# A change to a kernel

A Trainium2 kernel in raw Bass. Each change is traced through the code before it is run; then its result is given, and at the end why.

## The inputs

The reference program's inputs, by name, type and shape:

~~~text
x: float32 [16, 64, 128]
ctx_768: float32 [16, 64, 96]
L0_attn_Wq: float32 [128, 128]
L0_attn_bq: float32 [128]
L0_attn_Wk: float32 [128, 128]
L0_attn_bk: float32 [128]
L0_attn_Wv: float32 [128, 128]
L0_attn_bv: float32 [128]
L0_attn_Wo: float32 [128, 128]
L0_attn_bo: float32 [128]
L0_xattn_Wq: float32 [128, 512]
L0_xattn_Wk: float32 [96, 512]
L0_xattn_Wv: float32 [96, 512]
L0_xattn_Wo: float32 [512, 128]
L0_xattn_bo: float32 [128]
L0_ffn_gate_w: float32 [128, 8]
L0_ffn_exp_gate: float32 [8, 128, 176]
L0_ffn_exp_up: float32 [8, 128, 176]
L0_ffn_exp_down: float32 [8, 176, 128]
L0_ffn_sh_gate: float32 [2, 128, 176]
L0_ffn_sh_up: float32 [2, 128, 176]
L0_ffn_sh_down: float32 [2, 176, 128]
~~~

## The kernel

This version passes the check below. Parts that the changes do not touch are left out, as marked.

~~~python
from contextlib import ExitStack
import numpy as np
import concourse.bass as bass
from concourse import mybir
P = 128
B, S, D = 16, 64, 128
T = B * S
NT = T // P
HALF = T // 2
TPH = NT // 2
BPH = B // 2
H1, D1 = 16, 8
G, HG = 4, 4
H2, D2 = 8, 64
HP = H2 // 2
DC = 96
E, F, NSH = 8, 176, 2
# ... lines 18 to 20 left out
assert RT * P == E * F
EPS = 1e-5
SCALE1, SCALE2 = D1 ** -0.5, D2 ** -0.5
NU1, NU = 16, 24
# ... lines 25 to 34 stand in the diff
                  w_down, consts, rope, selector, out):
    f32, f16, i32 = mybir.dt.float32, mybir.dt.float16, mybir.dt.int32
    ALU, ACT, AX = mybir.AluOpType, mybir.ActivationFunctionType, mybir.AxisListType
    ctx = ExitStack()
    with ctx:
        def sb(name, shape, dt=f32):
            return ctx.enter_context(nc.sbuf_tensor(name, shape, dt))
        def sem(name):
            return ctx.enter_context(nc.semaphore(name))
        x_sb = sb("x_sb", [P, NT, D])
        xb_sb = sb("xb_sb", [P, NT, D])
        x2_sb = sb("x2_sb", [P, NT, D])
        x2b_sb = x_sb
# ... lines 48 to 56 stand in the diff
        rows_sb = sb("rows_sb", [P, 2, D])
        xwq_sb = sb("xwq_sb", [D, 2, H2 * D2], f16)
# ... lines 59 to 65 stand in the diff
        wg_sb = sb("wg_sb", [D, 2, FT], f16)
        wu_sb = sb("wu_sb", [D, 2, FT], f16)
        wd_sb = sb("wd_sb", [P, 2, KT * D], f16)
        consts_sb = sb("consts_sb", [P, D + HG + 2 + G + E * E])
        ident = consts_sb[:, 0:D]
        mask_h4 = consts_sb[:, D:D + HG]
        mask_h2 = consts_sb[:, D + HG:D + HG + 2]
        mask_g = consts_sb[:, D + HG + 2:D + HG + 2 + G]
        tri = consts_sb[:, D + HG + 2 + G:]
        rope_sb = sb("rope_sb", [D, 2, S])
# ... lines 76 to 97 stand in the diff
        st = sb("st", [P, TPH, 6])
        mv = sb("mv", [P, 2, TPH, 2])
        ve = sb("ve", [P, 2, TPH])
        rstd = sb("rstd", [P, 2, TPH])
        minus_half = sb("minus_half", [P, TPH])
# ... lines 103 to 117 left out
        raw = qG[:, :, :].rearrange("p g t -> p (g t)")
        attn_raw, xwq_raw = raw[:, 0:5 * D], raw[:, 5 * D:5 * D + CH]
        yT = qkr[:, HALF:]
        y_sb = x2_sb
# ... lines 122 to 137 stand in the diff
        act_c = sem("act_c")
        misc_full = [sem(f"misc_full{i}") for i in range(2)]
        misc_free = [sem(f"misc_free{i}") for i in range(2)]
        gw_split = sem("gw_split")
        kx_full, kx_free = sem("kx_full"), sem("kx_free")
        xn_ready = sem("xn_ready")
        var_ready = sem("var_ready")
# ... lines 145 to 151 stand in the diff
        e_ready = sem("e_ready")
        r_ready = sem("r_ready")
# ... lines 154 to 173 left out
        def misc(name):
            i = MISC.index(name)
            return i % 2, i // 2
        def misc_claim(pe, name):
            b, n = misc(name)
            if n:
                pe.wait_ge(misc_free[b], n)
            return bank[6 + b], misc_full[b]
        def misc_read(eng, name):
            b, n = misc(name)
            eng.wait_ge(misc_full[b], n + 1)
            return bank[6 + b], misc_free[b]
        def rows(k):
            return min(P, FT - k * P)
        CHUNKS = []
        for src, dst in ((w_gate, wg_sb), (w_up, wu_sb)):
            CHUNKS += [(src[:, c:min(c + CH, FT)], dst, D, slice(c, min(c + CH, FT))) for c in range(0, FT, CH)]
        for k in range(0, KT - 1, CH // D):
# ... lines 192 to 197 stand in the diff
            eng.wait_ge(chunk_in[c % 2], 16 * (c // 2 + 1))
        block = ctx.enter_context(nc.Block())
        @block.sync
# ... lines 201 to 211 stand in the diff
            load("xo", xwo_sb[:], xw_o)
# ... lines 213 to 222 stand in the diff
                    dst = dst.rearrange("p (k d) -> p k d", d=D)
                sp.dma_start(dst, src).then_inc(chunk_in[c % 2], 16)
            for hf in range(2):
                sp.wait_ge(y_ready, hf + 1)
                sp.dma_start(out[hf * HALF:(hf + 1) * HALF].rearrange("(n p) d -> p n d", p=P),
                             y_sb[:, hf * TPH:(hf + 1) * TPH, :]).then_inc(stored, 16)
# ... lines 229 to 236 stand in the diff
            def inverse_std(k):
                pool.wait_ge(var_ready, k + 1)
# ... lines 239 to 245 stand in the diff
                _, dst, r, cols = CHUNKS[c]
                pool.wait_ge(chunk_hi, c + 1)
                nc.gpsimd.tensor_tensor(dst[0:r, 1, cols], stage[c % 2][0:r, 0:cols.stop - cols.start],
                                        dst[0:r, 0, cols], ALU.subtract).then_inc(chunk_lo, 1)
# ... lines 250 to 254 left out
            def divide(u):
                pool.wait_ge(r_ready, u + 1)
                v = ex[:, u % NE, :].rearrange("p (c t) -> p c t", t=S)
                nc.gpsimd.tensor_tensor(v, v, rs[:, u % NE, :].unsqueeze(2).broadcast_to([P, BLK, S]),
                                        ALU.mult).then_inc(p_ready, 1)
            def x2_bias(hf):
                b, n = misc(f"wo_{hf}")
                pool.wait_ge(misc_free[b], n + 1)
# ... lines 263 to 284 stand in the diff
                if u == 19:
# ... lines 286 to 308 stand in the diff
            def chunk_float16(c):
                _, dst, r, cols = CHUNKS[c]
                landed(act, c)
                nc.scalar.copy(dst[0:r, 0, cols], stage[c % 2][0:r, 0:cols.stop - cols.start]).then_inc(chunk_hi, 1)
            def copy_xnT(stage, hf):
                ps, _ = misc_read(act, f"ln{stage}_{hf}")
# ... lines 315 to 321 stand in the diff
                        src = ps[b2 * S:(b2 + 1) * S, :].rearrange("p (n a h d) -> p n a h d", a=2, h=2, d=D1)[:, :, :, h2, :]
                        dst = VM[h2 * S:(h2 + 1) * S, b2, hf * TPH:(hf + 1) * TPH].rearrange(
                            "p n g a c -> p (n g) a c")
                        for a in range(2):
                            col = (2 * a + h2) * D1
                            ins = nc.scalar.copy(dst[:, :, a, col:col + D1], src[:, :, a, :])
                ins.then_inc(free, 1)
            def mask_qk(quad):
                act.wait_ge(rot_ready, quad + 1)
# ... lines 331 to 343 stand in the diff
                    act.wait_ge(t_full, u - NE + 1)
                nc.scalar.activation(ex[:, u % NE, :], sh[:, u % 2, :], ACT.Exp,
                                     scale=SCALE1 if u < NU1 else SCALE2).then_inc(e_ready, 1)
            def copy_t(u):
                act.wait_ge(t_full, u + 1)
                if u < NU1:
                    if u >= NPT:
                        act.wait_ge(pv_full, (u - NPT) // 4 + 1)
                    nc.scalar.copy(PT[:, u % NPT, :], tbank(u)[:, :]).then_inc(t_copied, 1)
                else:
                    if u == NU1:
                        act.wait_ge(zeroed, 3)
                    if u >= NU1 + 2:
                        act.wait_ge(pv_full, 4 + u - 2 - NU1 + 1)
                    src = tbank(u)[:, :].rearrange("p (c s) -> p c s", s=S)
                    for j in range(2):
                        r = slice(j * S, (j + 1) * S)
                        ins = nc.scalar.copy(PTx[r, u % 2, :, j, :], src[r])
                    ins.then_inc(t_copied, 1)
            def copy_cv(p):
                ps, free = misc_read(act, f"cv_{p}")
                for b2 in range(2):
                    for h2 in range(2):
                        src = ps[b2 * S:(b2 + 1) * S, :].rearrange("p (n h d) -> p n h d", h=2, d=D2)[:, :, h2, :]
                        ins = nc.scalar.copy(Vx[h2 * S:(h2 + 1) * S, 2 * p + b2, :, :], src)
# ... lines 369 to 382 stand in the diff
                    b, n = misc(f"xwo_{p - 2}")
                    act.wait_ge(misc_full[b], n + 1)
                nc.scalar.copy(OTx[:, p % 2, :, :].rearrange("p k s -> p (k s)"), pvb[:, :]).then_inc(pv_copied, 1)
# ... lines 386 to 396 left out
            def h_float16(u):
# ... lines 398 to 401 left out
                nc.scalar.copy(hs[0:r, u % 2, 0, :], hh[0:r, u % 2, :]).then_inc(h_hi, 1)
            def copy_yT(hf):
                act.wait_ge(down_done, KT * (hf + 1))
                if hf:
# ... lines 406 to 460 stand in the diff
                if u:
                    h_float16(u - 1)
                if u == 2:
                    copy_xnT(3, 1)
# ... lines 465 to 470 left out
        def _(dve):
            chain = [0]
            def link(ins):
                chain[0] += 1
                ins.then_inc(dve_c, 1)
                dve.wait_ge(dve_c, chain[0])
# ... lines 477 to 485 left out
            def normalise(k, src):
                hf = k % 2
                dve.wait_ge(rstd_ready, k + 1)
                if k >= 2:
                    b, n = misc(LN[k - 2])
                    dve.wait_ge(misc_full[b], n + 1)
                for n in range(TPH):
                    ins = nc.vector.tensor_scalar(xn_sb[:, hf, n, :], src[:, hf * TPH + n, :], mv[:, hf, n, 0:1],
                                                  rstd[:, hf, n:n + 1], ALU.subtract, ALU.mult)
                ins.then_inc(xn_ready, 1)
            def rest_xnT(k):
                tok = slice(k % 2 * HALF, (k % 2 + 1) * HALF)
                ps, free = misc_read(dve, LN[k])
                dve.wait_ge(xnT_hi, k + 1)
                nc.vector.tensor_tensor(xnT[:, 1, tok], ps[:, :], xnT[:, 0, tok], ALU.subtract).then_inc(free, 1)
            def rotate(quad):
                if quad == 0:
# ... lines 503 to 526 stand in the diff
                link(nc.vector.reduce_max(mx[:, u % 2, :], v, AX.X))
                if u >= 2:
                    dve.wait_ge(e_ready, u - 1)
                nc.vector.tensor_tensor(sh[:, u % 2, :].rearrange("p (c t) -> p c t", t=S), v,
                                        mx[:, u % 2, :].unsqueeze(2).broadcast_to([P, BLK, S]),
                                        ALU.subtract).then_inc(s_sub, 1)
            def sums(u):
                dve.wait_ge(e_ready, u + 1)
                if u >= NE:
                    dve.wait_ge(p_ready, u - NE + 1)
                link(nc.vector.reduce_sum(ls[:, u % NE, :], ex[:, u % NE, :].rearrange("p (c t) -> p c t", t=S), AX.X))
                nc.vector.reciprocal(rs[:, u % NE, :], ls[:, u % NE, :]).then_inc(r_ready, 1)
            def add_x2(hf):
                dve.wait_ge(xb_ready, 1)
                ps, free = misc_read(dve, f"wo_{hf}")
                tl = slice(hf * TPH, (hf + 1) * TPH)
                nc.vector.tensor_tensor(x2_sb[:, tl, :].rearrange("p n d -> p (n d)"), ps[:, :],
                                        xb_sb[:, tl, :].rearrange("p n d -> p (n d)"), ALU.add).then_inc(free, 1)
                b, n = misc(f"wo_{hf}")
                dve.wait_ge(misc_free[b], n + 1)
            def add_x3(p):
                if p in (0, TPH):
                    dve.wait_ge(xb_ready, 2 + p // TPH)
                ps, free = misc_read(dve, f"xwo_{p}")
# ... lines 551 to 556 left out
            def route(hf):
                ps, free = misc_read(dve, f"gate_{hf}")
                link(nc.vector.tensor_copy(lg[:].rearrange("p n e -> p (n e)"), ps[:, 0:TPH * E]))
                nc.vector.reduce_max(lm[:], ps[:, 0:TPH * E].rearrange("p (n e) -> p n e", e=E), AX.X).then_inc(free, 1)
                b, n = misc(f"gate_{hf}")
                dve.wait_ge(misc_free[b], n + 1)
# ... lines 563 to 578 left out
                if hf:
                    b, n = misc("wt_0")
                    dve.wait_ge(misc_full[b], n + 1)
                nc.vector.tensor_tensor(wte[:], wk[:], wrec[:].unsqueeze(2).broadcast_to([P, TPH, E]),
                                        ALU.mult).then_inc(wte_ready, 1)
# ... lines 584 to 590 stand in the diff
                nc.vector.tensor_tensor(wT[WLO:WLO + E, tok], ps[0:E, :], wT[0:E, tok], ALU.subtract).then_inc(free, 1)
                b, n = misc(f"wt_{hf}")
                dve.wait_ge(misc_free[b], n + 1)
            def hidden(u):
# ... lines 595 to 601 left out
                dst = hu[0:r, u % 2, :] if routed else hh[0:r, u % 2, :]
                nc.vector.tensor_tensor(dst, ubank(u)[0:r, :], sg[0:r, u % 2, :], ALU.mult).then_inc(hu_ready, 1)
                dve.wait_ge(hu_ready, u + 1)
                if routed:
                    dve.wait_ge(w_full, (u // KT) * RT + u % KT - (KT - RT) + 1)
                    nc.vector.tensor_tensor(hh[:, u % 2, :], wbank[:, :], hu[:, u % 2, :], ALU.mult).then_inc(h_ready, 1)
                else:
                    dve.sem_inc(h_ready, 1)
            def add_y(hf):
                ps, free = misc_read(dve, f"y_{hf}")
# ... lines 612 to 655 stand in the diff
                if j == 23:
                    statistics(4, x3_sb)
# ... lines 658 to 678 left out
        def _(pe):
            mm = nc.tensor.matmul
            claimed = [0]
            def claim(name):
                assert MISC[claimed[0]] == name, (MISC[claimed[0]], name)
                claimed[0] += 1
                return misc_claim(pe, name)
            def mm3(ps, w, x, start=True, stop=True):
                mm(ps, w[0], x[0], start=start, stop=False)
                mm(ps, w[0], x[1], start=False, stop=False)
                return mm(ps, w[1], x[0], start=False, stop=stop)
# ... lines 690 to 703 stand in the diff
                    pe.wait_ge(ld["cst"], 16)
                pe.wait_ge(xn_ready, 2 * (stage - 1) + hf + 1)
                for n in range(TPH):
                    ins = nc.tensor.transpose(ps[:, n * P:(n + 1) * P], xn_sb[:, hf, n, :], ident)
                ins.then_inc(full, 1)
            def xnT_wait(stage, hf):
                b, n = misc(f"ln{stage}_{hf}")
                pe.wait_ge(misc_free[b], n + 1)
            def queries_keys(quad):
                if quad == 0:
                    pe.wait_ge(aw_lo, 1)
                xnT_wait(1, quad // 2)
                for k, name in enumerate("qk"):
                    ps, full = claim(f"{name}_{quad}")
                    for i in range(2):
                        ins = mm3(ps[:, i * QT:(i + 1) * QT], [attn_w_sb[:, s, 2 * k + i, :] for s in range(2)],
                                  tokens(quad * QT, (quad + 1) * QT))
                    ins.then_inc(full, 1)
            def values(hf):
                xnT_wait(1, hf)
                ps, full = claim(f"v_{hf}")
                for n in range(TPH):
                    t = (hf * TPH + n) * P
                    ins = mm3(ps[:, n * P:(n + 1) * P], tokens(t, t + P), [attn_w_sb[:, s, 4, :] for s in range(2)])
                ins.then_inc(full, 1)
            def context_values(p):
# ... lines 730 to 743 stand in the diff
                            ins = mm(sbank(u)[b2 * S:(b2 + 1) * S, pp * HG * S:(pp + 1) * HG * S],
                                     qG[:, g, b * S:(b + 1) * S], kM[:, b].rearrange("p i t -> p (i t)"),
                                     start=True, stop=True)
                else:
                    p = u - NU1
                    if p % TPH == 0:
# ... lines 750 to 771 stand in the diff
                ins.then_inc(t_full, 1)
            def attend(quad):
                pe.wait_ge(t_copied, 4 * quad + 4)
                if quad % 2 == 0:
                    b, n = misc(f"v_{quad // 2}")
                    pe.wait_ge(misc_free[b], n + 1)
                if quad:
                    pe.wait_ge(pv_copied, quad)
                for pp in range(2):
                    for b2 in range(2):
                        tile = 2 * quad + pp
                        col = (2 * pp + b2) * S
                        for a in range(2):
                            for g in range(G):
                                ptg = PT[:, (4 * quad + g) % NPT, :].rearrange("p (c s) -> p c s", s=S)
                                ins = mm(pvb[32 * g:32 * (g + 1), col:col + S], VM[:, b2, tile, g, a, :],
                                         ptg[:, (2 * pp + a) * 2 + b2, :], start=(a == 0), stop=(a == 1),
                                         skip_group_check=True)
                ins.then_inc(pv_full, 1)
            def project_o(hf):
                ps, full = claim(f"wo_{hf}")
                pe.wait_ge(pv_copied, 2 * hf + 2)
                if hf == 0:
                    pe.wait_ge(ld["wo"], 16)
                for n in range(TPH):
                    t = (hf * TPH + n) * P
                    ins = mm(ps[:, n * P:(n + 1) * P], OT[:, t:t + P], wo_sb[:, :], start=True, stop=True)
                ins.then_inc(full, 1)
            def cross_queries(hf):
# ... lines 801 to 803 left out
                for hp in range(HP):
                    ps, full = claim(f"xq_{hf}_{hp}")
                    mm3(ps[:, :], [xwq_sb[:, s, hp * P:(hp + 1) * P] for s in range(2)],
                        tokens(hf * HALF, (hf + 1) * HALF)).then_inc(full, 1)
            def cross_attend(p):
# ... lines 809 to 818 stand in the diff
                        for c in range(2):
                            hp = 2 * j + c
                            ins = mm(o[c * S:(c + 1) * S, j, :, b2, :], Vx[:, 2 * p + b2, hp, :],
                                     PTx[:, u % 2, 2 * hp + b2, :, :], start=True, stop=True)
                ins.then_inc(pv_full, 1)
            def cross_project(p):
                if p == 0:
                    pe.wait_ge(ld["xo"], 16)
                ps, full = claim(f"xwo_{p}")
# ... lines 828 to 830 left out
                ins.then_inc(full, 1)
            def gate(hf):
                ps, full = claim(f"gate_{hf}")
# ... lines 834 to 839 left out
                ins.then_inc(full, 1)
            def transpose_w(hf):
                ps, full = claim(f"wt_{hf}")
# ... lines 843 to 862 left out
            def spread_w(u):
# ... lines 864 to 866 left out
                if u % KT == KT - RT:
                    b, n = misc(f"wt_{hf}")
                    pe.wait_ge(misc_free[b], n + 1)
                    if hf == 0:
                        pe.wait_ge(ld["sel"], 16)
# ... lines 872 to 885 left out
            def transpose_y(hf):
                ps, full = claim(f"y_{hf}")
                pe.wait_ge(yT_ready, hf + 1)
# ... lines 889 to 940 stand in the diff
            gate(0)
            cross_attend(NT - 1)
# ... lines 943 to 961 left out
def _tables():
# ... lines 963 to 965 left out
    mask_h4 = (row[:, None] // D1 % HG == np.arange(HG)).astype(f)
    mask_h2 = (row[:, None] // S == np.arange(2)).astype(f)
    mask_g = (row[:, None] // (HG * D1) == np.arange(G)).astype(f)
    tri = np.broadcast_to((np.arange(E)[None, :] < np.arange(E)[:, None]).astype(f).reshape(1, E * E), (P, E * E))
    consts = np.concatenate([ident, mask_h4, mask_h2, mask_g, tri], axis=1)
# ... lines 971 to 979 left out
def kernel(**inputs):
# ... lines 981 to 986 left out
    wq, wk, wv, wo = (a[f"L0_attn_W{n}"] for n in "qkvo")
    bq, bk, bv, bo = (a[f"L0_attn_b{n}"] for n in "qkvo")
    consts, rope, selector = _tables()
# ... lines 990 to 1011 left out
~~~

## The check

Each version is built for the chip and then run in the instruction-level simulator with its race detector on. The run must end, and the outputs must be finite and agree with the reference within bounds. A version can fail by a data race, a semaphore race, a deadlock, NaN or inf, wrong values, a read of memory that it has not written, or a refusal by the build. The simulator fills memory that was never written with NaN and refuses most reads of bytes that still belong to an earlier tile.

## Change 1, to the kernel above

~~~diff
--- before.py
+++ after.py
@@ -25,10 +25,11 @@
 BLK = 8
 WLO = 32
 ORDER = list(range(RT, KT)) + list(range(RT))
-MISC = (["ln1_0", "q_0", "k_0", "v_0", "q_1", "k_1", "ln1_1", "q_2", "k_2", "cv_0", "cv_1", "cv_2", "v_1", "cv_3",
-         "q_3", "k_3", "cv_4", "cv_5", "cv_6", "cv_7", "wo_0", "ln2_0"]
-        + [f"xq_0_{i}" for i in range(HP)] + ["wo_1", "ln2_1"] + [f"xq_1_{i}" for i in range(HP)]
-        + [f"xwo_{p}" for p in range(6)] + ["ln3_0", "gate_0", "xwo_6", "xwo_7"]
+MISC = (["ln1_0", "q_0", "k_0", "ln1_1", "q_1", "k_1", "v_0", "cv_0", "q_2", "k_2", "cv_1", "cv_2", "v_1", "cv_3",
+         "q_3", "k_3", "wo_0", "ln2_0", "kx_4"]
+        + [f"xq_0_{i}" for i in range(HP)] + ["kx_5", "wo_1", "kx_6", "kx_7", "cv_4", "ln2_1", "cv_5"]
+        + [f"xq_1_{i}" for i in range(HP)] + ["cv_6", "xwo_0", "cv_7"]
+        + [f"xwo_{p}" for p in range(1, 6)] + ["ln3_0", "gate_0", "xwo_6", "xwo_7"]
         + ["ln3_1", "wt_0", "gate_1", "wt_1", "y_0", "y_1"])
 LN = ["ln1_0", "ln1_1", "ln2_0", "ln2_1", "ln3_0", "ln3_1"]
 def decoder_layer(nc, x, ctxT, attn_w, attn_b, bias_rows, xw_q, xw_k, xw_v, xw_o, gate_w, w_gate, w_up,
@@ -48,9 +49,7 @@
         x3_sb = xb_sb
         xn_sb = sb("xn_sb", [P, 2, TPH, D])
         xnT = sb("xnT", [D, 2, T], f16)
-        ctxT_OT = sb("ctxT_OT", [P, T])
-        ctxT_sb = ctxT_OT[0:DC, :]
-        OT = ctxT_OT
+        ctxT_sb = sb("ctxT_sb", [P, T])
         attn_w_sb = sb("attn_w_sb", [D, 2, 5, D], f16)
         wo_sb = sb("wo_sb", [D, D])
         attn_b_sb = sb("attn_b_sb", [D, 5])
@@ -59,7 +58,7 @@
         CH = H2 * D2
         xwk_sb = sb("xwk_sb", [P, CH])
         xwv_sb = sb("xwv_sb", [P, CH])
-        stage = [xwk_sb, xwv_sb]
+        stage = [sb(f"stage{i}", [P, CH]) for i in range(2)]
         xwo_sb = sb("xwo_sb", [P, HP, D])
         gate_raw = sb("gate_raw", [D, E])
         gate_sb = sb("gate_sb", [D, 2, E], f16)
@@ -76,22 +75,22 @@
         sel_sb = sb("sel_sb", [P, RT * P], f16)
         QT = 4 * S
         t12 = sb("t12", [D, 2 * HALF])
-        t1, t2 = t12[:, 0:QT], t12[:, QT:2 * QT]
+        OT = t12
         qkr = sb("qkr", [D, 2 * HALF])
-        qr, kr = (qkr[:, i * HALF:(i + 1) * HALF].rearrange("p (r t) -> p r t", r=2) for i in range(2))
+        qr, kr = (qkr[:, :].rearrange("p (r k t) -> p r k t", r=2, k=2)[:, :, i, :] for i in range(2))
         qG = sb("qG", [D, G, T])
         kM = sb("kM", [D, B, HG, S])
         VM = sb("VM", [P, 2, NT, G, 2, 32])
         kxM = sb("kxM", [P, HP, B, 2, S])
         Vx = sb("Vx", [P, B, HP, D2])
-        qx = sb("qx", [P, HP, HALF])
+        qx = qG
         mx = sb("mx", [P, 2, BLK])
         NE = 4
         sh = sb("sh", [P, 2, BLK * S])
         ex = sb("ex", [P, NE, BLK * S])
         ls = sb("ls", [P, NE, BLK])
         rs = sb("rs", [P, NE, BLK])
-        NPT = 5
+        NPT = 7
         PT = sb("PT", [P, NPT, BLK * S])
         PTx = sb("PTx", [P, 2, BLK, 2, S])
         OTx = t12[:, 0:2 * HP * P].rearrange("p (r k s) -> p r k s", r=2, k=HP)
@@ -122,16 +121,18 @@
         bank = [ctx.enter_context(nc.psum_tensor(f"bank{i}", [P, 512], f32)) for i in range(8)]
         sbank = lambda u: bank[u % 3]
         tbank = lambda u: bank[3 + u % 2]
+        kxbank = lambda i: bank[3 + i % 3]
         pvb = bank[5]
         gbank = lambda u: bank[u % 2]
         ubank = lambda u: bank[2 + u % 2]
         wbank = bank[4]
-        ld = {n: sem(f"ld_{n}") for n in ("x", "ctx", "aw", "wo", "ab", "rows", "xq", "xk", "xv", "xo", "gw",
+        ld = {n: sem(f"ld_{n}") for n in ("x0", "x1", "ctx", "aw", "wo", "ab", "rows", "xq", "xk", "xv", "xo", "gw",
                                           "cst", "rope", "sel")}
         chunk_in = [sem(f"chunk_in{i}") for i in range(2)]
         chunk_hi = sem("chunk_hi")
         chunk_lo = sem("chunk_lo")
         aw_hi, aw_lo = sem("aw_hi"), sem("aw_lo")
+        padded = sem("padded")
         zeroed = sem("zeroed")
         dve_c = sem("dve_c")
         pool_c = sem("pool_c")
@@ -145,7 +146,8 @@
         rstd_ready = sem("rstd_ready")
         xnT_hi = sem("xnT_hi")
         rot_ready = sem("rot_ready")
-        masked = sem("masked")
+        q_masked = sem("q_masked")
+        k_masked = sem("k_masked")
         vm_ready = sem("vm_ready")
         s_full = sem("s_full")
         s_sub = sem("s_sub")
@@ -192,6 +194,8 @@
             n = min(CH // D, KT - 1 - k)
             CHUNKS.append((w_down[k * P:(k + n) * P].rearrange("(k p) d -> p k d", p=P), wd_sb, P,
                            slice(k * D, (k + n) * D)))
+        CHUNK_AT = [3, 4, 5, 6, 7, 8, 9, 18, 19, 20, 21, 22, 23]
+        assert len(CHUNK_AT) == len(CHUNKS) + 1
         last = FT - (KT - 1) * P
         CHUNKS.append((w_down[(KT - 1) * P:FT], wd_sb, last, slice((KT - 1) * D, KT * D)))
         def landed(eng, c):
@@ -201,11 +205,15 @@
         def _(sp):
             def load(name, dst, src):
                 sp.dma_start(dst, src).then_inc(ld[name], 16)
-            load("x", x_sb[:], x.rearrange("(n p) d -> p n d", p=P))
-            load("cst", consts_sb[:], consts)
+            def load_x(hf):
+                sp.dma_start(x_sb[:, hf * TPH:(hf + 1) * TPH, :],
+                             x[hf * HALF:(hf + 1) * HALF].rearrange("(n p) d -> p n d", p=P)).then_inc(ld[f"x{hf}"], 16)
+            load_x(0)
             load("aw", attn_raw, attn_w.rearrange("p k d -> p (k d)")[:, 0:5 * D])
-            load("ab", attn_b_sb[:], attn_b)
+            load_x(1)
+            load("xk", xwk_sb[0:DC, :], xw_k)
             load("rope", rope_sb[:], rope)
+            load("xv", xwv_sb[0:DC, :], xw_v)
             load("xq", xwq_raw, xw_q)
             load("rows", rows_sb[:], bias_rows.unsqueeze(0).broadcast_to([P, 2, D]))
             load("wo", wo_sb[:], attn_w[:, 5, :])
@@ -213,10 +221,7 @@
             load("gw", gate_raw[:], gate_w)
             load("sel", sel_sb[:], selector)
             for c, (src, _, r, cols) in enumerate(CHUNKS):
-                if c < 2:
-                    b, n = misc("cv_7")
-                    sp.wait_ge(misc_full[b], n + 1)
-                else:
+                if c >= 2:
                     sp.wait_ge(chunk_lo, c - 1)
                 dst = stage[c % 2][0:r, 0:cols.stop - cols.start]
                 if len(src.shape) == 3:
@@ -229,8 +234,6 @@
             sp.wait_ge(stored, 32)
         @block.gpsimd
         def _(pool):
-            nc.gpsimd.memset(minus_half[:], -0.5).then_inc(zeroed, 1)
-            nc.gpsimd.memset(VM[:], 0.0).then_inc(zeroed, 1)
             def rest(dst, src, k):
                 pool.wait_ge(aw_hi, k)
                 nc.gpsimd.tensor_tensor(dst[1], src, dst[0], ALU.subtract).then_inc(aw_lo, 1)
@@ -239,7 +242,7 @@
                 if k >= 2:
                     pool.wait_ge(xn_ready, k - 1)
                 nc.gpsimd.tensor_scalar(ve[:, k % 2, :], mv[:, k % 2, :, 1], EPS, None, ALU.add).then_inc(pool_c, 1)
-                pool.wait_ge(pool_c, k + 1)
+                pool.wait_ge(pool_c, k + 2)
                 nc.gpsimd.tensor_tensor(rstd[:, k % 2, :], ve[:, k % 2, :], minus_half[:],
                                         ALU.pow).then_inc(rstd_ready, 1)
             def split_chunk(c):
@@ -263,22 +266,25 @@
                 tl = slice(hf * TPH, (hf + 1) * TPH)
                 nc.gpsimd.tensor_tensor(x2b_sb[:, tl, :], x2_sb[:, tl, :],
                                         rows_sb[:, 1:2, :].broadcast_to([P, TPH, D]), ALU.add).then_inc(xb_ready, 1)
+            nc.gpsimd.memset(minus_half[:], -0.5).then_inc(pool_c, 1)
+            pool.wait_ge(pool_c, 1)
             inverse_std(0)
+            rest([attn_w_sb[:, i].rearrange("p k d -> p (k d)") for i in range(2)], attn_raw, 1)
             inverse_std(1)
-            rest([attn_w_sb[:, i].rearrange("p k d -> p (k d)") for i in range(2)], attn_raw, 1)
             rest([xwq_sb[:, i] for i in range(2)], xwq_raw, 2)
-            nc.gpsimd.memset(PTx[:], 0.0).then_inc(zeroed, 1)
+            nc.gpsimd.memset(VM[:], 0.0).then_inc(zeroed, 1)
             nc.gpsimd.memset(wT[:], 0.0).then_inc(zeroed, 1)
-            pool.wait_ge(ld["x"], 16)
             pool.wait_ge(ld["rows"], 16)
             pool.wait_ge(xn_ready, 2)
             nc.gpsimd.tensor_tensor(xb_sb[:], x_sb[:], rows_sb[:, 0:1, :].broadcast_to([P, NT, D]),
                                     ALU.add).then_inc(xb_ready, 1)
             for u in range(NU):
                 divide(u)
-                if u == 10:
+                if u == 1:
+                    nc.gpsimd.memset(PTx[:], 0.0).then_inc(zeroed, 1)
+                if u == 11:
                     inverse_std(2)
-                if u == 12:
+                if u == 15:
                     x2_bias(0)
                 if u == 17:
                     inverse_std(3)
@@ -286,23 +292,27 @@
                     x2_bias(1)
                 if u == 22:
                     inverse_std(4)
-                if 8 <= u and u - 8 < len(CHUNKS):
-                    split_chunk(u - 8)
+                if u in CHUNK_AT:
+                    split_chunk(CHUNK_AT.index(u))
             inverse_std(5)
             for u in range(2 * KT):
                 split_h(u)
         @block.scalar
         def _(act):
             def copy_kx(i):
-                act.wait_ge(kx_full, i + 1)
+                hp, hf = i % HP, i // HP
+                if hf == 0:
+                    act.wait_ge(kx_full, i + 1)
+                    ps, free = kxbank(i), kx_free
+                else:
+                    ps, free = misc_read(act, f"kx_{i}")
                 if i == 0:
                     act.wait_ge(ld["cst"], 16)
-                hp, hf = i // 2, i % 2
-                src = bank[3 + i % 2][:, :].rearrange("p (b t) -> p b t", t=S)
+                src = ps[:, :].rearrange("p (b t) -> p b t", t=S)
                 for j in range(2):
                     ins = nc.scalar.activation(kxM[:, hp, hf * BPH:(hf + 1) * BPH, j, :], src, ACT.Copy,
                                                scale=mask_h2[:, j:j + 1])
-                ins.then_inc(kx_free, 1)
+                ins.then_inc(free, 1)
             def split_weights(dst, src, name):
                 act.wait_ge(ld[name], 16)
                 nc.scalar.copy(dst, src).then_inc(aw_hi, 1)
@@ -315,7 +325,7 @@
                 nc.scalar.copy(xnT[:, 0, hf * HALF:(hf + 1) * HALF], ps[:, :]).then_inc(xnT_hi, 1)
             def copy_v(hf):
                 if hf == 0:
-                    act.wait_ge(zeroed, 2)
+                    act.wait_ge(zeroed, 1)
                 ps, free = misc_read(act, f"v_{hf}")
                 for b2 in range(2):
                     for h2 in range(2):
@@ -331,13 +341,16 @@
                 if quad == 0:
                     act.wait_ge(aw_lo, 2)
                 for g in range(G):
-                    nc.scalar.activation(qG[:, g, quad * QT:(quad + 1) * QT], qr[:, quad % 2, :], ACT.Copy,
-                                         scale=mask_g[:, g:g + 1])
+                    ins = nc.scalar.activation(qG[:, g, quad * QT:(quad + 1) * QT], qr[:, quad % 2, :], ACT.Copy,
+                                               scale=mask_g[:, g:g + 1])
+                ins.then_inc(q_masked, 1)
+                if quad < 2:
+                    return
                 for i in range(HG):
                     ins = nc.scalar.activation(kM[:, 4 * quad:4 * quad + 4, i, :],
                                                kr[:, quad % 2, :].rearrange("p (b t) -> p b t", t=S), ACT.Copy,
                                                scale=mask_h4[:, i:i + 1])
-                ins.then_inc(masked, 1)
+                ins.then_inc(k_masked, 1)
             def exponentials(u):
                 act.wait_ge(s_sub, u + 1)
                 if u >= NE:
@@ -369,14 +382,15 @@
                 ins.then_inc(free, 1)
             def copy_ot(quad):
                 act.wait_ge(pv_full, quad + 1)
+                if quad == 0:
+                    act.wait_ge(rot_ready, 4)
                 nc.scalar.activation(OT[:, quad * QT:(quad + 1) * QT], pvb[:, 0:QT], ACT.Identity,
                                      bias=attn_b_sb[:, 4:5]).then_inc(pv_copied, 1)
             def copy_xq(hf):
-                if hf:
-                    act.wait_ge(s_full, NU1 + TPH)
+                act.wait_ge(s_full, NU1 if hf else NU1 // 2)
                 for hp in range(HP):
                     ps, free = misc_read(act, f"xq_{hf}_{hp}")
-                    nc.scalar.copy(qx[:, hp, :], ps[:, :]).then_inc(free, 1)
+                    nc.scalar.copy(qx[:, hp, hf * HALF:(hf + 1) * HALF], ps[:, :]).then_inc(free, 1)
             def copy_otx(p):
                 act.wait_ge(pv_full, 4 + p + 1)
                 if p >= 2:
@@ -406,55 +420,69 @@
                     b, n = misc("y_0")
                     act.wait_ge(misc_full[b], n + 1)
                 nc.scalar.copy(yT, pvb[:, :]).then_inc(yT_ready, 1)
-            act.dma_start(ctxT_sb, ctxT).then_inc(ld["ctx"], 16)
-            act.dma_start(xwk_sb[0:DC, :], xw_k).then_inc(ld["xk"], 16)
-            act.dma_start(xwv_sb[0:DC, :], xw_v).then_inc(ld["xv"], 16)
-            for i in range(2):
-                copy_kx(i)
+            act.dma_start(ctxT_sb[0:DC, :], ctxT).then_inc(ld["ctx"], 16)
+            act.dma_start(consts_sb[:], consts).then_inc(ld["cst"], 16)
+            act.dma_start(attn_b_sb[:], attn_b).then_inc(ld["ab"], 16)
             split_weights(attn_w_sb[:, 0].rearrange("p k d -> p (k d)"), attn_raw, "aw")
+            copy_xnT(1, 0)
             split_weights(xwq_sb[:, 0], xwq_raw, "xq")
-            for i in range(2, 4):
-                copy_kx(i)
-            copy_xnT(1, 0)
-            act.wait_ge(ld["ab"], 16)
-            copy_kx(4)
-            copy_kx(5)
+            copy_kx(0)
+            copy_kx(1)
+            copy_xnT(1, 1)
             mask_qk(0)
-            copy_v(0)
-            copy_kx(6)
-            copy_kx(7)
-            copy_xnT(1, 1)
+            copy_kx(2)
             mask_qk(1)
+            copy_kx(3)
             for j in range(NU + 4):
                 if j < NU:
                     exponentials(j)
+                if j == 0:
+                    copy_v(0)
                 if 2 <= j < NU + 2:
                     copy_t(j - 2)
                 if j == 1:
                     copy_cv(0)
-                if 2 <= j <= 8:
-                    copy_cv(j - 1)
                 if j == 3:
                     mask_qk(2)
+                    copy_cv(1)
+                if j == 4:
+                    copy_cv(2)
+                if j == 5:
                     copy_v(1)
-                if j == 5:
+                if j == 6:
+                    copy_cv(3)
+                if j == 8:
                     mask_qk(3)
                 if j in (6, 10, 14, 18):
                     copy_ot(j // 4 - 1)
-                if j == 13:
+                if j == 14:
                     copy_xnT(2, 0)
+                if j == 15:
+                    copy_kx(4)
                     copy_xq(0)
+                if j == 16:
+                    copy_kx(5)
+                if j == 18:
+                    copy_kx(6)
+                    copy_kx(7)
+                if j == 19:
+                    copy_cv(4)
+                    copy_xnT(2, 1)
+                    copy_cv(5)
                 if j - 3 >= NU1 and j - 3 < NU:
                     copy_otx(j - 3 - NU1)
                 if j == 19:
-                    copy_xnT(2, 1)
                     copy_xq(1)
+                if j == 20:
+                    copy_cv(6)
+                if j == 21:
+                    copy_cv(7)
                 if j == 24:
                     copy_xnT(3, 0)
                 if j == 25:
                     router_exp(0)
-                if 9 <= j and j - 9 < len(CHUNKS):
-                    chunk_float16(j - 9)
+                if j in CHUNK_AT:
+                    chunk_float16(CHUNK_AT.index(j))
             for u in range(2 * KT + 1):
                 if u < 2 * KT:
                     silu(u)
@@ -503,24 +531,32 @@
                     dve.wait_ge(ld["rope"], 16)
                     dve.wait_ge(ld["ab"], 16)
                 if quad >= 2:
-                    dve.wait_ge(masked, quad - 1)
-                for k, (name, dst) in enumerate((("q", qr), ("k", kr))):
+                    dve.wait_ge(q_masked, quad - 1)
+                for k, name in enumerate("qk"):
                     ps, free = misc_read(dve, f"{name}_{quad}")
-                    for i, t in ((0, t1), (1, t2)):
+                    for i in range(2):
                         ins = nc.vector.scalar_tensor_tensor(
-                            t.rearrange("p (b s) -> p b s", s=S),
+                            t12[:, (2 * k + i) * QT:(2 * k + i + 1) * QT].rearrange("p (b s) -> p b s", s=S),
                             ps[:, i * QT:(i + 1) * QT].rearrange("p (b s) -> p b s", s=S),
                             attn_b_sb[:, 2 * k + i:2 * k + i + 1],
                             rope_sb[:, i:i + 1, :].broadcast_to([D, 4, S]), ALU.add, ALU.mult)
                     ins.then_inc(free, 1)
+                for name in "qk":
                     b, n = misc(f"{name}_{quad}")
                     dve.wait_ge(misc_free[b], n + 1)
-                    ins = nc.vector.tensor_tensor(dst[:, quad % 2, :], t1, t2, ALU.add)
-                    if k == 0:
-                        link(ins)
-                    else:
-                        ins.then_inc(rot_ready, 1)
-                        dve.wait_ge(rot_ready, quad + 1)
+                t = t12[:, :].rearrange("p (k i t) -> p k i t", k=2, i=2)
+                nc.vector.tensor_tensor(qkr[:, quad % 2 * HALF:(quad % 2 + 1) * HALF].rearrange(
+                    "p (k t) -> p k t", k=2), t[:, :, 0, :], t[:, :, 1, :], ALU.add).then_inc(rot_ready, 1)
+                dve.wait_ge(rot_ready, quad + 1)
+            def mask_k(quad):
+                if quad == 0:
+                    dve.wait_ge(ld["cst"], 16)
+                for i in range(HG):
+                    ins = nc.vector.tensor_scalar(kM[:, 4 * quad:4 * quad + 4, i, :],
+                                                  kr[:, quad % 2, :].rearrange("p (b t) -> p b t", t=S),
+                                                  mask_h4[:, i:i + 1], None, ALU.mult)
+                ins.then_inc(k_masked, 1)
+                dve.wait_ge(k_masked, quad + 1)
             def shift(u):
                 dve.wait_ge(s_full, u + 1)
                 v = sbank(u)[:, :].rearrange("p (c t) -> p c t", t=S)
@@ -584,7 +620,7 @@
                 dve.wait_ge(wte_ready, hf + 1)
             def split_wT(hf):
                 if hf == 0:
-                    dve.wait_ge(zeroed, 3)
+                    dve.wait_ge(zeroed, 2)
                 ps, free = misc_read(dve, f"wt_{hf}")
                 tok = slice(hf * HALF, (hf + 1) * HALF)
                 link(nc.vector.tensor_copy(wT[0:E, tok], ps[0:E, :]))
@@ -612,44 +648,47 @@
                 tl = slice(hf * TPH, (hf + 1) * TPH)
                 nc.vector.tensor_tensor(y_sb[:, tl, :].rearrange("p n d -> p (n d)"), ps[:, :],
                                         x3_sb[:, tl, :].rearrange("p n d -> p (n d)"), ALU.add).then_inc(y_ready, 1)
-            dve.wait_ge(ld["x"], 16)
+            for t in (ctxT_sb, xwk_sb, xwv_sb):
+                nc.vector.memset(t[DC:P, :], 0.0).then_inc(padded, 1)
+            dve.wait_ge(ld["x0"], 16)
             statistics(0, x_sb)
+            dve.wait_ge(ld["x1"], 16)
+            normalise(0, x_sb)
             statistics(1, x_sb)
-            dve.wait_ge(zeroed, 1)
-            normalise(0, x_sb)
+            rest_xnT(0)
             normalise(1, x_sb)
-            rest_xnT(0)
             rotate(0)
+            mask_k(0)
+            rest_xnT(1)
             rotate(1)
-            rest_xnT(1)
+            mask_k(1)
             for j in range(NU + 4):
                 if j < NU:
                     shift(j)
-                if 1 <= j < NU + 1 and j != 20:
+                if 1 <= j < NU + 1:
                     sums(j - 1)
-                if j == 2:
+                if j == 3:
                     rotate(2)
                 if j == 8:
+                    rotate(3)
+                if j == 10:
                     dve.wait_ge(ld["gw"], 16)
                     nc.vector.tensor_copy(gate_sb[:, 0, :], gate_raw[:]).then_inc(gw_split, 1)
                     dve.wait_ge(gw_split, 1)
                     nc.vector.tensor_tensor(gate_sb[:, 1, :], gate_raw[:], gate_sb[:, 0, :],
                                             ALU.subtract).then_inc(gw_split, 1)
-                if j == 4:
-                    rotate(3)
-                if j == 11:
+                if j == 12:
                     add_x2(0)
                     statistics(2, x2_sb)
-                if j == 12:
+                if j == 13:
                     normalise(2, x2_sb)
-                if j == 13:
+                if j == 15:
                     rest_xnT(2)
                 if j == 18:
                     add_x2(1)
                     statistics(3, x2_sb)
+                    normalise(3, x2_sb)
                 if j == 19:
-                    normalise(3, x2_sb)
-                    sums(19)
                     rest_xnT(3)
                 if 0 <= j - 4 - NU1 < NT:
                     add_x3(j - 4 - NU1)
@@ -690,14 +729,19 @@
             def tokens(a, b):
                 return xnT[:, 0, a:b], xnT[:, 1, a:b]
             def context_keys(i):
-                hp, hf = i // 2, i % 2
+                hp, hf = i % HP, i // HP
                 if i == 0:
                     pe.wait_ge(ld["ctx"], 16)
                     pe.wait_ge(ld["xk"], 16)
-                if i >= 2:
-                    pe.wait_ge(kx_free, i - 1)
-                mm(bank[3 + i % 2][:, :], xwk_sb[0:DC, hp * P:(hp + 1) * P], ctxT_sb[:, hf * HALF:(hf + 1) * HALF],
-                   start=True, stop=True).then_inc(kx_full, 1)
+                    pe.wait_ge(padded, 3)
+                if hf == 0:
+                    if i >= 3:
+                        pe.wait_ge(kx_free, i - 2)
+                    ps, full = kxbank(i), kx_full
+                else:
+                    ps, full = claim(f"kx_{i}")
+                mm(ps[:, :], xwk_sb[:, hp * P:(hp + 1) * P], ctxT_sb[:, hf * HALF:(hf + 1) * HALF],
+                   start=True, stop=True).then_inc(full, 1)
             def transpose_xn(stage, hf):
                 ps, full = claim(f"ln{stage}_{hf}")
                 if stage == 1 and hf == 0:
@@ -730,14 +774,15 @@
                 ps, full = claim(f"cv_{p}")
                 if p == 0:
                     pe.wait_ge(ld["xv"], 16)
-                mm(ps[:, :], ctxT_sb[:, p * P:(p + 1) * P], xwv_sb[0:DC, :], start=True, stop=True).then_inc(full, 1)
+                mm(ps[:, :], ctxT_sb[:, p * P:(p + 1) * P], xwv_sb[:, :], start=True, stop=True).then_inc(full, 1)
             def scores(u):
                 if u >= 3:
                     pe.wait_ge(s_sub, u - 2)
                 if u < NU1:
                     quad, g = u // 4, u % 4
                     if g == 0:
-                        pe.wait_ge(masked, quad + 1)
+                        pe.wait_ge(q_masked, quad + 1)
+                        pe.wait_ge(k_masked, quad + 1)
                     for pp in range(2):
                         for b2 in range(2):
                             b = 4 * quad + 2 * pp + b2
@@ -750,22 +795,22 @@
                         for hp in range(HP - 2, HP):
                             b, n = misc(f"xq_{p // TPH}_{hp}")
                             pe.wait_ge(misc_free[b], n + 1)
-                    if p == 0:
-                        pe.wait_ge(kx_free, 8)
+                    if p == TPH:
+                        for i in (2 * HP - 2, 2 * HP - 1):
+                            b, n = misc(f"kx_{i}")
+                            pe.wait_ge(misc_free[b], n + 1)
                     for hp in range(HP):
                         for b2 in range(2):
                             b = 2 * p + b2
                             ins = mm(sbank(u)[b2 * S:(b2 + 1) * S, hp * P:(hp + 1) * P],
-                                     qx[:, hp, (b % BPH) * S:(b % BPH + 1) * S], kxM[:, hp, b].rearrange("p j t -> p (j t)"),
+                                     qx[:, hp, b * S:(b + 1) * S], kxM[:, hp, b].rearrange("p j t -> p (j t)"),
                                      start=True, stop=True)
                 ins.then_inc(s_full, 1)
             def transpose_p(u):
                 pe.wait_ge(p_ready, u + 1)
                 if u == 0:
-                    pe.wait_ge(kx_free, 7)
-                elif u == 1:
-                    pe.wait_ge(kx_free, 8)
-                else:
+                    pe.wait_ge(kx_free, HP)
+                if u >= 2:
                     pe.wait_ge(t_copied, u - 1)
                 for c in range(4):
                     ins = nc.tensor.transpose(tbank(u)[:, c * P:(c + 1) * P], ex[:, u % NE, c * P:(c + 1) * P], ident)
@@ -809,10 +854,8 @@
                 u = NU1 + p
                 pe.wait_ge(t_copied, u + 1)
                 pe.wait_ge(pv_copied, 4 + p)
-                if p == 0:
-                    for q in (6, 7):
-                        b, n = misc(f"cv_{q}")
-                        pe.wait_ge(misc_free[b], n + 1)
+                b, n = misc(f"cv_{p}")
+                pe.wait_ge(misc_free[b], n + 1)
                 o = pvb[:, :].rearrange("p (j h b s) -> p j h b s", j=2, h=2, b=2)
                 for j in range(2):
                     for b2 in range(2):
@@ -889,52 +932,65 @@
                 for n in range(TPH):
                     ins = nc.tensor.transpose(ps[:, n * P:(n + 1) * P], yT[:, n * P:(n + 1) * P], ident)
                 ins.then_inc(full, 1)
-            for i in range(4):
-                context_keys(i)
+            context_keys(0)
             transpose_xn(1, 0)
+            context_keys(1)
             queries_keys(0)
-            context_keys(4)
-            context_keys(5)
-            values(0)
+            transpose_xn(1, 1)
+            context_keys(2)
             queries_keys(1)
-            context_keys(6)
-            context_keys(7)
-            transpose_xn(1, 1)
+            context_keys(3)
             for u in range(3):
                 scores(u)
+            values(0)
+            context_values(0)
             queries_keys(2)
-            context_values(0)
             context_values(1)
             for i in range(NU):
+                if i + 3 < NU and not 13 <= i <= 18:
+                    scores(i + 3)
+                if i == 18:
+                    scores(20)
+                    scores(21)
                 transpose_p(i)
                 if i == 1:
                     context_values(2)
+                if i == 2:
                     values(1)
-                if i == 2:
+                if i == 3:
                     context_values(3)
                     queries_keys(3)
-                if i + 3 < NU and not 17 <= i <= 18:
-                    scores(i + 3)
-                if 3 <= i <= 6:
-                    context_values(i + 1)
-                if i in (3, 7, 11, 15):
-                    attend(i // 4)
+                if i in (4, 8, 12):
+                    attend(i // 4 - 1)
                 if i == 9:
                     project_o(0)
-                if i == 11:
+                if i == 12:
                     transpose_xn(2, 0)
-                if i == 12:
+                if i == 13:
+                    context_keys(4)
+                if i == 14:
                     cross_queries(0)
+                if i == 15:
+                    context_keys(5)
+                    scores(16)
+                    attend(3)
+                    scores(17)
+                    scores(18)
+                    project_o(1)
+                    context_keys(6)
+                    context_keys(7)
+                    context_values(4)
                 if i == 16:
-                    project_o(1)
+                    scores(19)
                 if i - 1 >= NU1:
                     cross_attend(i - 1 - NU1)
                 if i == 17:
                     transpose_xn(2, 1)
-                if i == 18:
+                    context_values(5)
                     cross_queries(1)
-                    scores(20)
-                    scores(21)
+                    context_values(6)
+                if i == 19:
+                    context_values(7)
                 if i - 2 >= NU1:
                     cross_project(i - 2 - NU1)
             transpose_xn(3, 0)
~~~

### Trace

1. Hunks in order.
- MISC: new order of claims on banks 6 and 7; adds kx_4..kx_7.
- ctxT_sb gets its own [P,T] tensor; OT becomes t12; stage becomes two new [P,CH] tensors.
- t12 is used whole by rotate; qkr is split as (r k t); qx aliases qG; NPT goes from 5 to 7.
- kxbank uses banks 3 to 5; ld x0/x1, padded, q_masked and k_masked are added; CHUNK_AT is added.
- sync: x loads in halves, xk/xv move here, cst/ab/ctx move to scalar; the chunk wait on cv_7 goes.
- gpsimd: memsets move, and pool_c counts one more.
- scalar: copy_kx, mask_qk, copy_ot, copy_xq and the schedule change.
- vector: pads, rotate, mask_k and the schedule change.
- tensor: context_keys, scores, transpose_p, cross_attend and the schedule change.

2. MISC against the tensor order. PE issues ln1_0, q_0, k_0, ln1_1, q_1, k_1, v_0, cv_0, q_2, k_2, cv_1, then cv_2 (i=1), v_1 (i=2), cv_3, q_3, k_3 (i=3), wo_0 (i=9), ln2_0 (12), kx_4 (13), xq_0_0..3 (14), kx_5, wo_1, kx_6, kx_7, cv_4 (15), then at i=17 ln2_1, cv_5, xq_1 four, cv_6. At i=18 cross_project(0) gives xwo_0, at i=19 context_values(7) gives cv_7, then xwo_1. This matches MISC: cv_6, xwo_0, cv_7, xwo_1. xwo_2..5 fall at i=20..23. The assert in `claim` holds.

3. Parity. Indices: ln1_0 0, q_0 1, k_0 2, ln1_1 3, q_1 4, k_1 5, v_0 6, cv_0 7, q_2 8, k_2 9, cv_1 10, cv_2 11, v_1 12, cv_3 13, q_3 14, k_3 15, wo_0 16, ln2_0 17, kx_4 18, xq_0_0..3 19-22, kx_5 23, wo_1 24, kx_6 25, kx_7 26, cv_4 27, ln2_1 28, cv_5 29, xq_1 30-33, cv_6 34, xwo_0 35, cv_7 36, xwo_1..5 37-41. Each claim waits for the bank's previous reader. The free increments on one bank come from different engines, but a later one needs a later full, so the counts stay ordered.

4. Startup. PE: context_keys(0) waits on ctx, xk and padded 3. The pads `t[DC:P, :]` cover partitions 96..127 and the DMAs write 0:DC, so the 128-row operands are fully written and disjoint. xwv also falls under padded 3. Does the ident read before ld["cst"]? transpose_xn(1,0) waits on it.
DVE: statistics(0), then normalise(0) waits rstd_ready 1; Pool memsets minus_half, waits pool_c 1, and inverse_std(0) waits pool_c 2 = k+2. Statistics(1) comes after normalise(0). `st` is shared between halves, but the statistics body is left out. Pool order: inverse_std(0), rest 1 (aw_hi 1), inverse_std(1), rest 2 (aw_hi 2). Scalar gives aw_hi 1, then copy_xnT(1,0), then aw_hi 2, with no cycle: rstd for half 1 needs only aw_hi 1. PE queries_keys(0) waits aw_lo 1.

5. x halves: does xb_sb read x_sb without its load wait? `pool.wait_ge(xn_ready, 2)` follows both normalises, which read both halves after x0 and x1. Ordered.

6. The scalar engine reads mask columns. copy_kx(0) waits on cst before mask_qk(0); attn_b column 4 in copy_ot follows `act.wait_ge(rot_ready, 4)`, and rotate(0) waited on ld ab. mask_qk(quad) waits rot_ready quad+1.

7. Startup cycle test on banks 6 and 7. q_0 (bank 7), k_0 (6), ln1_1 (7, after q_0 free by rotate(0)). DVE rotate(0) follows normalise(1), whose k=1 has no misc wait, and rest_xnT(0). q_1 (bank 6) waits for k_0's release by rotate(0); queries_keys(1) needs xnT_wait(1, 0), since quad//2=0. k_1 (7) waits for ln1_1 read by rest_xnT(1), which DVE does before rotate(1) and which waits xnT_hi 2, scalar copy_xnT(1,1). Scalar before it: copy_kx(0), copy_kx(1); PE context_keys(1) precedes queries_keys(0). Clear. copy_kx(2) follows mask_qk(0); context_keys(2) is issued before queries_keys(1) with i=2 <3, so no wait. context_keys(3) on bank 3 waits kx_free 1, given by copy_kx(0).

8. kM is written by DVE for quads 0,1 and by scalar for 2,3; can k_masked be met by different increments? DVE increments to 2, then scalar mask_qk(2) and (3). mask_qk(2) needs rot_ready 3, which DVE sends after `dve.wait_ge(k_masked, quad + 1)` for quad 1. So the third increment is always after the second. PE waits quad+1. Unambiguous.

9. rotate(2) overwrites qkr slot 0, read by scalar mask_qk(0) and by DVE mask_k(0). q_masked 1 covers scalar; k_masked 1 was waited on DVE. rotate(3) waits q_masked 2, k_masked 2 was waited. But do slots 2,3 read later? yT = qkr[:,HALF:] is late. t12: rotate(quad) writes t12 after the previous rotate's add ended (`rot_ready` waited). The two k loops write four separate quarters. Both frees are waited before the add. With kr's layout (r k t), qkr[:, quad%2*HALF...] as (k t) puts k=0 at q, matching qr. The add covers [D,2,256], legal.

10. OT=t12 [128,1024], which holds T=1024 columns; copy_ot(0) waits rot_ready 4. OTx also aliases t12: `OTx = t12[:, 0:2 * HP * P]`, all 1024 columns. Is there a write of OTx before project_o finished? copy_otx(0) at j=19 waits pv_full 5, from cross_attend(0), i=17 on PE, after project_o(1) at i=15 in PE program order. Matmuls complete in program order on TensorE by the Trainium skill's tensor page, so pv_full 5 implies project_o(1) has read OT. For a detector, cross_attend(0) also waits on t_copied and cv_0. The PE queue is in order. Closed.

11. qx=qG, [D,4,1024] both; qG holds quads in column slices. copy_xq(0) waits s_full 8, so scores 0..7 (quads 0,1, columns 0..511) are done; it writes columns 0..511. copy_xq(1) waits s_full 16, all self scores done. Cross scores p=0..3 read columns 0..511, disjoint from copy_xq(1). Good.

12. Banks 3 to 5. kx: 0→3, 1→4, 2→5, 3→3. transpose_p(0) on bank 3 waits kx_free 4, which covers bank 4 too, and bank 5 before attend(0). Good.

13. Schedule with the in-order queues, j trips. Scalar before the loop: copy_kx(3). Scalar j=0: exponentials(0), copy_v(0) (VM memset, zeroed 1). PE: scores 0..2 need masked 1; v_0 (bank 6, index 6) needs q_1 free; its predecessor index 4; values(0) fine. cv_0 (7) needs k_1. q_2 (8, bank 6) needs v_0 free; k_2 (9) needs cv_0 free, scalar j=1 copy_cv(0), which follows exponentials(1), needing shift(1) and scores(1): issued. cv_1 (10) needs q_2's release: DVE rotate(2) at j=3, after shift(3), which needs scores(3), issued only at i=0 after context_values(1)!

14. Test that as a question: does PE block at cv_1 until rotate(2), while DVE is at shift(3)? PE order: queries_keys(2), context_values(1), then the loop with scores(3) at i=0. context_values(1) claims cv_1, index 10, bank 0, n=5, and waits misc_free[0] ≥ 5. Bank 0 frees are ln1_0, k_0, q_1, v_0, q_2: the fifth is q_2. q_2's free is `ins.then_inc(free, 1)` in rotate(2). DVE in the loop: j=0 shift(0); j=1 shift(1), sums(0); j=2 shift(2), sums(1); j=3 shift(3) first: `dve.wait_ge(s_full, u + 1)` = 4. s_full 4 needs scores(3), behind context_values(1) in the same queue. In the printed loop `shift(j)` comes before `if j == 3: rotate(2)`. The fifth free needs DVE past shift(3), shift(3) needs scores(3), and scores(3) needs PE past the claim of cv_1. Each waits on the other.

15. Could another increment of misc_free[0] break the cycle? ln1_0 is freed once by rest_xnT(0), k_0 and q_1 once each in rotate, v_0 once in copy_v(0). Index 12 (v_1) and 14 (q_3) come later in PE order. Bank 0's fifth free can only be q_2. Could scores(3) be issued earlier? The prologue loop is `for u in range(3)`, and the next scores call is `scores(i + 3)` in the i loop. s_full has one increment per scores call, so it stops at 3. The old order put rotate(2) at j=2, after shift(2) only, where s_full 3 sufficed; the move to j=3 closes the cycle. No slack exists in the raw waits, as the queues wait in order.

16. Remaining places, briefly. Stage now has own tensors, so the dropped cv_7 wait is not needed; chunks c≥2 still wait chunk_lo c-1. CHUNK_AT has 13 entries: wg and wu need 3 chunks each if FT is 1408 (E*F), w_down with KT=11 gives 3 of four tiles (10 tiles) less the last, so 9+... FT is left out, and the assert `len(CHUNK_AT) == len(CHUNKS) + 1` cannot be settled from printed lines. Space: the total is not formable, as some tensors are left out. zeroed counts: VM 1, wT 2, PTx 3; copy_t, which writes PTx, waits 3, split_wT waits 2, copy_v waits 1, all from Pool in order.

17. Forecast. The memory hazards tested (OT over t12, qx over qG, kx banks, k_masked across engines) close on explicit waits. The blocked claim of cv_1 does not: PE waits for misc_free[0] ≥ 5, DVE for s_full ≥ 4, on every schedule and before any output is written. A hang is expected early in the attention loop, with no race or bad value met before it in the traced lines.

Verdict before the run: it deadlocks (chance of passing: 3 in 100).

### Result

The version deadlocked.

~~~text
DeadlockException: Deadlock detected!
simulate(): machine quiescent with 50 timeline(s) still parked — deadlock:
  core 0 I-120: parked on SemWait { wait: SyncWait { sync_type: semaphore, id: 144, ant_name: Some("r_ready"), wait_mode: sem_ge_imm, wait_value: Some(3), wait_reg: None }, receive_overhead_ns: 35 }
  core 0 I-1586: parked on SemWait { wait: SyncWait { sync_type: semaphore, id: 128, ant_name: Some("misc_free0"), wait_mode: sem_ge_imm, wait_value: Some(5), wait_reg: None }, receive_overhead_ns: 29 }
[cut]
~~~

## Trying a fix

Step 14 found it: `misc_free0` at 5 is the tensor engine's `cv_1` claim; `r_ready` at 3 is `divide(2)`, starved behind `shift(3)`. The message is cut. The same slip, work queued behind its own consumer, recurs at `copy_cv(3)`, `rotate(3)`, `scores(16)`, `scores(17)`, `project_o(1)` and `context_values(4)`.

~~~diff
--- before.py
+++ after.py
@@ -450,5 +450,4 @@
                 if j == 5:
                     copy_v(1)
-                if j == 6:
                     copy_cv(3)
                 if j == 8:
@@ -668,7 +667,7 @@
                 if 1 <= j < NU + 1:
                     sums(j - 1)
-                if j == 3:
+                if j == 2:
                     rotate(2)
-                if j == 8:
+                if j == 6:
                     rotate(3)
                 if j == 10:
@@ -971,16 +970,16 @@
                 if i == 14:
                     cross_queries(0)
+                    scores(16)
+                    scores(17)
                 if i == 15:
                     context_keys(5)
-                    scores(16)
                     attend(3)
-                    scores(17)
                     scores(18)
+                if i == 16:
+                    scores(19)
                     project_o(1)
                     context_keys(6)
                     context_keys(7)
                     context_values(4)
-                if i == 16:
-                    scores(19)
                 if i - 1 >= NU1:
                     cross_attend(i - 1 - NU1)
~~~

`rotate(2)` now needs only `s_full` 3. `copy_cv(3)` precedes `copy_t(4)`; `rotate(3)` precedes `sums(7)`, so `copy_ot(0)` can pass. `scores(16)` precedes `transpose_p(15)`, `scores(17)` precedes `attend(3)`, and `project_o(1)` follows `transpose_p(16)`. The `MISC` order and every wait stay. A retrace through `xwo_5` finds no further cycle. Left-out lines and a race never reached before are the remaining risk. Chance of passing: 77 in 100.

The patched version passed the check.

The run confirms that the schedule as patched completes with right values; the patched version was not run on a chip. It cures the cycle by order alone, with no wait or check loosened. Only the first cycle was seen in a run; the moves for the other six places were tested together, so no run shows that any of them is needed alone. Given up are a few placements, such as `project_o(1)` at i=15, now at i=16. The new buffers and the `MISC` order stay.

## Why change 1 failed

The deciding rule comes from the code: a wait blocks everything behind it in its engine's program. A release may therefore not stand behind work whose input is queued behind the claim that needs the release. Before the change `rotate(2)` stood at j=2, where `shift(2)` needs only the scores of the prologue. A chip would hang as well, because these are the program's own semaphore waits.

The trace in hindsight. Step 14 decided it, and step 15 excluded any other fifth release; the result confirms the wait value 5. The values that step 16 supposed, an `FT` of 1408 and a `KT` of 11, rested on left-out lines and are refuted: they give 3 + 3 + 3 = 9 entries before the last, while the assert, which held since the version reached the simulator, requires 12. That settles the open doubt about `CHUNK_AT`.

The trace stopped at the first cycle and missed later ones, none run alone. `copy_ot(0)` at j=6 waits for `rot_ready` 4, but `rotate(3)` follows `sums(7)`, which needs `exponentials(7)`, behind `copy_ot(0)` on the scalar engine. Step 10 quoted that wait without testing it for a cycle. `transpose_p(15)` needs `sums(15)`, which stands behind `shift(16)`, while `scores(16)` is queued behind `transpose_p(15)`. `attend(3)` waits for `t_copied` 16; `copy_t(15)` stands behind `exponentials(17)`, and that needs `scores(17)`, queued behind `attend(3)`. The claim of `k_3` waits for the release of `cv_3`, but `copy_cv(3)` follows `copy_t(4)`, which needs `transpose_p(4)`, queued behind that claim. `project_o(1)` waits for `pv_copied` 4, but `copy_ot(3)` follows `copy_t(16)`, which needs `transpose_p(16)`, queued behind `project_o(1)`. The patched version moves `copy_cv(3)`, `rotate(3)` and both `scores` calls forward, and `project_o(1)` back behind `transpose_p(16)`.

Step 1 is also wrong in one detail: the ctx load was already on the scalar engine, and only cst and ab move there.

To carry over. When a claim order over shared banks and the engines' schedules are changed together, find for each claim the instruction that frees the previous user of that bank. Check that nothing queued before that release needs work queued behind the claim. Do the same for every other wait, and go on to the end of the schedule after the first cycle is found.
